# A change to a kernel

A Trainium2 kernel in raw Bass. Each change is traced through the code before it is run; then its result is given, and at the end why.

## The inputs

From the reference program:

~~~python
kernel_name = 'mk_hybrid_d1_jaxref_r8_39ab5f'
~~~

The reference program's inputs, by name, type and shape:

~~~text
L0_attn_a_content: float32 [4, 1024, 128]
L0_attn_a_Wq: float32 [128, 128]
L0_attn_a_Wk: float32 [128, 128]
L0_attn_a_Wv: float32 [128, 128]
L0_attn_b_w_qkv: float32 [384, 128]
L0_attn_b_w_out: float32 [128, 128]
L0_attn_b_b_out: float32 [128]
L0_ffn_router_w: float32 [128, 8]
L0_ffn_expert_bias: float32 [8]
L0_ffn_w1: float32 [8, 128, 128]
L0_ffn_w2: float32 [8, 128, 128]
L0_ffn_w3: float32 [8, 128, 128]
L0_ffn_sw1: float32 [128, 128]
L0_ffn_sw2: float32 [128, 128]
L0_ffn_sw3: float32 [128, 128]
~~~

## The kernel

This version passes the check below. Parts that the changes do not touch are left out, as marked.

~~~python
from contextlib import ExitStack
import numpy as np
import concourse.bass as bass
from concourse import mybir
F32 = mybir.dt.float32
BF16 = mybir.dt.bfloat16
F32R = mybir.dt.float32r
ALU = mybir.AluOpType
ACT = mybir.ActivationFunctionType
AX = mybir.AxisListType
P = 128
B = 4
S = 1024
D = 128
HD = 8
NG = 4
GH = 4
GR = GH * HD
NT = S // P
TILES = B * NT
CHUNK = 512
CT = CHUNK // P
CHUNKS = B * S // CHUNK
HALVES = S // CHUNK
E = 8
# ... lines 26 to 31 left out
SLOTS = 4
# ... lines 33 to 38 left out
UNITS = CT * HALVES * 2
# ... lines 40 to 45 left out
WEIGH_LAG = 2
FILL_AT = 3
# ... lines 48 to 53 stand in the diff
STORES = 3
SCALAR, VECTOR = "read by ScalarE", "read by VectorE"
READER = {"turn": SCALAR, "q": SCALAR, "k": SCALAR, "v": SCALAR, "logits": SCALAR, "h1": SCALAR, "y": SCALAR,
          "exp": SCALAR, "oturn": SCALAR, "omix": SCALAR, "maxima": SCALAR, "sums": SCALAR,
          "qk": VECTOR, "scores": VECTOR, "h3": VECTOR, "mix": VECTOR}
# ... lines 59 to 63 left out
def place(p):
    layer, of_layer = divmod(p, SPANS)
    b, of_batch = divmod(of_layer, NG * HALVES)
    half, g = divmod(of_batch, NG)
    return layer * GROUPS + b * NG + g, half
def span_of(n, half):
    layer, b, g = group_of(n)
    return layer * SPANS + (b * HALVES + half) * NG + g
def group_of(n):
    return n // GROUPS, n % GROUPS // NG, n % NG
def masked_after(n):
    return n < GROUPS
# ... lines 76 to 86 left out
def diagonal(blk):
    n, half = place(blk // NT)
    return masked_after(n) and blk % NT // CT == half
def staged(at, *stages):
    out = {}
    for later, item in stages:
        out.setdefault(at + later, []).append(item)
    return out
def add_side(side, more):
# ... lines 96 to 117 stand in the diff
        add_side(side, prepared(layer, c + h, at + 3 * h))
    at += 3 * width + 10
    add_side(side, chained(layer, c, width, at))
    return side, at + 10
def woven():
    side = {110: [("bweights",)]}
    for c in range(CT, CHUNKS):
# ... lines 125 to 135 stand in the diff
            more, at = routed(3, c + 1 - width, width, at + 8 - 3 * (width - 1))
            add_side(side, more)
            ready += [at] * width
    free = 0
    for chunk, at in enumerate(ready):
        for e in range(NE):
            free = max(free, at)
            if free + 9 >= TOTAL:
                break
            add_side(side, feed_forward(chunk * NE + e, free))
            free += PACE if free < LATE_FROM else LATE_PACE
# ... lines 147 to 153 stand in the diff
    if unit % UNITS == UNITS - 1:
        items.append(("combine", unit // UNITS))
    return items
def attention(side):
    items = []
    for p in range(2 * SPANS):
        add_side(side, {(p + 1) * UNITS + TURN_AT + 1 - LEAD: [("maxima", p)]})
    for step in range(TOTAL):
        blk, part = divmod(step, 2)
        if step % UNITS == 0 and step:
            n, half = place(step // UNITS - 1)
# ... lines 165 to 183 left out
def begun():
    plan = []
# ... lines 186 to 192 left out
    side = {6: [("load", 2)], 16: [("load", 3)], UNITS + TURN_AT + 1: [("maxima", 0)]}
    for unit in range(LEAD):
        plan += side.get(unit, []) + scores_of(unit)
    return plan
# ... lines 197 to 203 stand in the diff
    stages = [[("oturn", c)], [("omix", c), ("oadd", c)], [("stats", 3, c), ("moments", 3, c), ("apply", 3, c)],
              [("turn", 3, c)], [("logits", 3, c)], [("chain", 3, c, 1, k) for k in range(CHAIN)]]
# ... lines 206 to 216 stand in the diff
    return items
def make_plan():
    side = woven()
    items = begun() + attention(side)
# ... lines 221 to 224 left out
class Counts:
    def __init__(self, plan):
        self.uses = {SCALAR: {}, VECTOR: {}}
        self.ring, self.order = {}, []
        self.kind = {}
        for item in plan:
# ... lines 231 to 237 left out
        self.turns, self.scaled, self.chains, chained = {}, {}, {}, 0
        for item in plan:
# ... lines 240 to 243 left out
            if item[0] == "chain":
                _, layer, c, width, k = item
                assert chained % CHAIN == k
# ... lines 247 to 252 stand in the diff
        for item in plan:
            if item[0] == "load":
                slot = item[1] % SLOTS
# ... lines 256 to 261 stand in the diff
        i = self.ring[item] - BANKS
        return self.order[i] if i >= 0 else None
    def added_before(self, item, plan):
        return sum(1 for other in plan[:plan.index(item)] if other[0] in ("gate", "oadd"))
    def nth(self, *item):
        return self.kind[item[0]][item]
    def readers_of_turn(self, t):
        item = next(item for item, k in self.turns.items() if k == t)
        if item[0] == "oturn":
            return [("omix", item[1])]
        _, layer, c = item
# ... lines 273 to 275 left out
def allocate(nc, ctx):
    m = Buffers()
    def sb(name, shape, dt=F32):
        return ctx.enter_context(nc.sbuf_tensor(name, shape, dt))
    m.x = sb("x", [P, TILES * D])
    m.attn = sb("attn", [P, 2, CT * D])
# ... lines 282 to 291 left out
    m.w_hi, m.w_lo = (sb(name, [P, 2, NE, D], F32R) for name in ("w_hi", "w_lo"))
    m.gates = sb("gates", [P, TILES, NE])
# ... lines 294 to 300 stand in the diff
    m.xt = sb("xt", [P, 2, CHUNK])
    m.x_hi, m.x_lo = (sb(name, [P, X_SLOTS, CHUNK], F32R) for name in ("x_hi", "x_lo"))
    m.limbs = sb("limbs", [P, LIMBS, 2 * CHUNK], F32R)
    m.prod_c = sb("prod_c", [P, 2 * CHUNK])
# ... lines 305 to 318 left out
    m.sums = sb("sums", [P, S])
    m.recip = sb("recip", [P, NT, GH, 1])
    m.heads = sb("heads", [P, NT, GH, HD])
# ... lines 322 to 329 left out
    ps_banks = ctx.enter_context(nc.psum_tensor("ps_banks", [P, BANKS, CHUNK], F32))
# ... lines 331 to 335 left out
def signals(nc, ctx):
    s = Buffers()
    def sem(name):
        return ctx.enter_context(nc.semaphore(name))
    s.x_first = [sem(f"x_first{h}") for h in range(HALVES)]
    s.x_loaded = [sem(f"x_loaded{b}") for b in range(B)]
# ... lines 342 to 349 stand in the diff
    s.stored = [sem(f"stored{h}") for h in range(HALVES)]
    s.group_loaded = [sem(f"group_loaded{slot}") for slot in range(SLOTS)]
# ... lines 352 to 360 stand in the diff
    return s
def tile_cols(tile):
    return slice(tile * D, (tile + 1) * D)
def chunk_cols(c):
    return slice(c * CHUNK, (c + 1) * CHUNK)
# ... lines 366 to 376 left out
def sync_program(sp, m, s, a, out, plan, counts):
    def first_loads():
# ... lines 379 to 385 left out
        for dst, src in ((m.w_q[:, 0, 0, :], a["a_wq"]), (m.w_q[:, 1, 0, :], a["a_wk"]), (m.w_v[:, :], a["a_wv"])):
            sp.dma_start(dst, src).then_inc(s.a_weights, DMA)
        for b in range(1, B):
            x_load(b)
        for n, (routed, shared) in enumerate((("w1", "sw1"), ("w3", "sw3"))):
# ... lines 391 to 394 left out
        for dst, src in ((m.w_out[:, :], a["b_wout"]), (m.b_out[:, :], a["b_bias"].partition_broadcast(P)),
                         (m.w_router[:, :], a["router"]), (m.e_bias[:, :], a["e_bias"].partition_broadcast(P))):
            sp.dma_start(dst, src).then_inc(s.other_weights, DMA)
    def b_weights():
        last = ("k", 0, CHUNKS - 1), ("v", 0, CHUNKS - 1)
        for item in last:
            sp.wait_ge(s.filled[READER[item[0]]], counts.use(*item) + 1)
        for dst, src in ((m.w_q[:, 0, 0, :], a["b_wq"]), (m.w_q[:, 1, 0, :], a["b_wk"]),
                         (m.w_q[:, 0, 1, :], a["b_wq_swapped"]), (m.w_q[:, 1, 1, :], a["b_wk_swapped"]),
                         (m.w_v[:, :], a["b_wv"]), (m.rope[:, :, :], a["rope"])):
# ... lines 405 to 416 left out
        layer, b, g = group_of(n)
# ... lines 418 to 422 left out
        for i, dst in enumerate((m.qx, m.kx)):
# ... lines 424 to 428 left out
        n, half = place(p)
# ... lines 430 to 462 left out
def pool_program(pool, m, s, plan, counts):
# ... lines 464 to 480 left out
    def split_weights():
# ... lines 482 to 484 left out
        for n in range(2):
            pool.wait_ge(s.w_high, n + 1)
            pool.tensor_scalar(m.w_hi[:, n, :, :], m.raw_w13[:, n, :, :], 1.0, 0.0, ALU.mult, ALU.add
                               ).then_inc(s.w_high, 1)
            pool.wait_ge(s.w_high, n + 2)
            pool.tensor_tensor(m.w_lo[:, n, :, :], m.raw_w13[:, n, :, :], m.w_hi[:, n, :, :].bitcast(F32),
# ... lines 491 to 508 stand in the diff
        pool.wait_ge(s.product, c + 1)
        pool.tensor_tensor(m.prod_c[:, :], m.prod_c[:, :], m.prod_s[:, :], ALU.add).then_inc(s.rotated, 1)
    def low_limb(layer, c):
        n = counts.nth("store", layer, c)
# ... lines 513 to 523 stand in the diff
        pool.wait_ge(s.split, LIMBS * p + 1)
        pool.tensor_tensor(m.mlimbs[:, 1, :], m.turned_max[:, :], m.mlimbs[:, 0, :].bitcast(F32), ALU.subtract
# ... lines 526 to 554 stand in the diff
            part = m.scaled[:, i % 2, t * D:(t + 1) * D]
            last = pool.tensor_scalar(part, part, m.gates[:, c * CT + t, e:e + 1], 0.0, ALU.mult, ALU.add)
        last.then_inc(s.weighted, 1)
        x = m.x[:, chunk_cols(c)]
        pool.wait_ge(s.weighted, k + 1)
        pool.tensor_tensor(x, x, m.scaled[:, i % 2, :], ALU.add).then_inc(s.added, 1)
# ... lines 561 to 567 stand in the diff
    def add_bias(c):
        x = m.x[:, chunk_cols(c)].rearrange("p (t d) -> p t d", d=D)
# ... lines 570 to 576 stand in the diff
        if kind == "wsplit":
            split_weights()
        elif kind == "moments":
# ... lines 580 to 587 left out
            low_limb(*of)
        elif kind == "maxima":
# ... lines 590 to 597 stand in the diff
            add_gated(*of)
        elif kind == "oadd":
            pool.wait_ge(s.biased, of[0] + 1)
            add_scaled(("omix", *of), of[0])
def scalar_program(act, m, s, plan, counts):
    def take(item):
        act.wait_ge(s.filled[SCALAR], counts.use(*item) + 1)
        return m.banks[counts.bank(*item)]
    def turn(item):
        bank = take(item)
        t = counts.turns[item]
        if t >= 2:
            for reader in counts.readers_of_turn(t - 2):
                act.wait_ge(s.filled[READER[reader[0]]], counts.use(*reader) + 1)
            done = [k for k in counts.turns if k[0] == "turn" and k[1] % 2 and counts.turns[k] <= t - 2]
            if done:
                act.wait_ge(s.x_low, len(done))
        if item[0] == "oturn" or item[1] % 2 == 0:
            act.activation(m.xt[:, t % 2, :], bank, ACT.Copy).then_inc(s.freed[SCALAR], 1)
            return
        layer, c = item[1:]
        act.activation(m.xt[:, t % 2, :], bank, ACT.Copy)
        before = (counts.nth("logits", layer, c) - X_SLOTS + 1) * NE - 1
        if before >= 0:
            act.wait_ge(s.filled[VECTOR], counts.use("h3", before) + 1)
        act.activation(m.x_hi[:, x_slot(counts, layer, c), :], bank, ACT.Copy).then_inc(s.freed[SCALAR], 1)
# ... lines 624 to 629 left out
        bank = take(("qk"[i], 0, c))
        cols = slice(i * CHUNK, (i + 1) * CHUNK)
# ... lines 632 to 639 left out
        bank = take(("v", layer, c)).rearrange("p (t n d h) -> p t n h d", t=CT, n=NG, h=GH)
# ... lines 641 to 647 left out
        bank = take(("exp", blk, k))
# ... lines 649 to 655 left out
    def copy_sums(p):
        act.wait_ge(s.weighed, NT * (p + 1))
        if p >= 2:
            act.wait_ge(s.finished, p - 1)
        act.activation(m.sums[:, p % 2 * CHUNK:(p % 2 + 1) * CHUNK], m.acc, ACT.Copy).then_inc(s.acc_copied, 1)
    def keep_turned_sums(p):
        bank = take(("sums", p))
        act.activation(m.sums[:, p % 2 * CHUNK:(p % 2 + 1) * CHUNK], bank, ACT.Copy).then_inc(s.freed[SCALAR], 1)
    def keep_turned_max(p):
        bank = take(("maxima", p))
        if p:
            act.wait_ge(s.split, LIMBS * p)
        act.activation(m.turned_max[:, :], bank[0:GH * CT, 0:P], ACT.Copy).then_inc(s.freed[SCALAR], 1)
    def keep_logits(layer, c):
        bank = take(("logits", layer, c))
# ... lines 671 to 675 left out
        act.activation(m.logits[:, b % 2, h * CT:(h + 1) * CT, :].rearrange("p t e -> p (t e)"), bank[:, 0:CT * E],
                       ACT.Copy).then_inc(s.freed[SCALAR], 1)
    def chain_exp(layer, c, width):
        i = counts.chains[(layer, c)]
        act.wait_ge(s.step, CHAIN * i + 2)
        act.activation(m.room[:, 0, 0:width * CT, :], m.room[:, 0, 0:width * CT, :], ACT.Exp).then_inc(s.exped, 1)
# ... lines 682 to 688 stand in the diff
                act.wait_ge(s.hidden, k - 1)
            act.activation(m.first[:, k % 2, :], bank, ACT.Copy).then_inc(s.freed[SCALAR], 1)
        else:
            act.activation(m.silu[:, k % 2, :], bank, ACT.Silu).then_inc(s.freed[SCALAR], 1)
    def mixed(item):
        bank = take(item)
# ... lines 695 to 697 left out
        act.activation(m.scaled[:, i % 2, :], bank, ACT.Copy).then_inc(s.freed[SCALAR], 1)
    for item in plan:
        kind, *of = item
        if kind in ("turn", "oturn"):
# ... lines 702 to 704 left out
        elif kind in ("q", "k"):
# ... lines 706 to 722 left out
        elif kind in ("y", "omix"):
            mixed(item)
def vector_program(dve, m, s, plan, counts):
    def take(item):
        dve.wait_ge(s.filled[VECTOR], counts.use(*item) + 1)
        return m.banks[counts.bank(*item)]
    def statistics(layer, c):
# ... lines 730 to 733 left out
        elif layer == 1:
            dve.wait_ge(s.headed, (c + 1) * NG)
# ... lines 736 to 739 left out
        if i >= 2:
            dve.wait_ge(s.rstd_done, i - 1)
        for t in range(CT):
            dve.bn_stats(m.stats[:, i % 2, t, :], m.x[:, tile_cols(c * CT + t)]).then_inc(s.moments, 1)
    def moments(layer, c):
        i = counts.nth("stats", layer, c)
# ... lines 746 to 756 stand in the diff
        n = counts.nth("store", layer, c)
        if use == 0 and i == 0:
            dve.wait_ge(s.low, n)
            if c == 0:
                for h in range(HALVES):
                    dve.wait_ge(s.stored[h], DMA * STORES * n // HALVES)
        if c and use and i == 0:
            dve.wait_ge(s.rotated, c)
        h = c % HALVES
        dst = (m.prod_s if use else m.prod_c)[:, i * CHUNK:(i + 1) * CHUNK]
# ... lines 767 to 773 stand in the diff
        i, half = divmod(unit % UNITS // 2, HALVES)
        col = heads_of(unit)[k] * CT + i
# ... lines 776 to 823 stand in the diff
        else:
            dve.scalar_tensor_tensor(m.hid[:, k % 2, :], m.silu[:, k % 2, :], 2.0, bank, ALU.mult, ALU.mult
                                     ).then_inc(s.freed[VECTOR], 1)
    def add_mixed(k):
        bank = take(("mix", k))
        layer, c, e = ffn_unit(k)
        dve.wait_ge(s.gated, counts.chains[(layer, c)] + 1)
        dve.wait_ge(s.constants, 1)
        dve.wait_ge(s.added, counts.added_before(("mix", k), plan))
# ... lines 833 to 835 left out
        for t in range(CT):
            tile = c * CT + t
            x = m.x[:, tile_cols(tile)]
            last = dve.scalar_tensor_tensor(x, bank[:, t * D:(t + 1) * D], m.gates[:, tile, e:e + 1], x,
                                            ALU.mult, ALU.add)
        last.then_inc(s.mixed, 1)
        dve.wait_ge(s.mixed, i + 1)
        dve.sem_inc(s.freed[VECTOR], 1)
    def chain(layer, c, width, k):
        i = counts.chains[(layer, c)]
        tiles = width * CT
        logits = m.logits[:, c // HALVES % 2, c % HALVES * CT:c % HALVES * CT + tiles, :]
        prob, sel, eq, hot, sel2, hot2 = (m.room[:, n, 0:tiles, :] for n in range(6))
        small, rank = m.small[:, :, 0:tiles], m.rank[:, 0:tiles, :]
        def wide(n):
# ... lines 851 to 857 stand in the diff
            dve.wait_ge(s.other_weights, DMA * 6)
            dve.wait_ge(s.constants, 1)
        if CHAIN * i + k:
            dve.wait_ge(s.step, CHAIN * i + k)
        src, out = (sel, hot) if k < 12 else (sel2, hot2)
        if k == 0:
            done = dve.tensor_reduce(small[:, 0, :], logits, AX.X, ALU.max)
        elif k == 1:
            done = dve.tensor_tensor(prob, logits, wide(0), ALU.subtract)
        elif k == 2:
            done = dve.tensor_reduce(small[:, 1, :], prob, AX.X, ALU.add)
        elif k == 3:
            done = dve.reciprocal(small[:, 1, :], small[:, 1, :])
# ... lines 871 to 875 left out
        elif k in (6, 12):
            done = dve.tensor_reduce(small[:, 2, :], src, AX.X, ALU.max)
        elif k in (7, 13):
            done = dve.tensor_tensor(eq, src, wide(2), ALU.is_equal)
        elif k in (8, 14):
            done = dve.tensor_tensor(eq, eq, rank, ALU.mult)
        elif k in (9, 15):
            done = dve.tensor_reduce(small[:, 3, :], eq, AX.X, ALU.max)
        elif k in (10, 16):
            done = dve.tensor_tensor(out, rank, wide(3), ALU.is_equal)
        elif k == 11:
            done = dve.scalar_tensor_tensor(sel2, hot, -3.0e38, sel, ALU.mult, ALU.add)
        elif k == 17:
            done = dve.tensor_tensor(hot, hot, hot2, ALU.add)
        else:
            done = dve.tensor_tensor(m.gates[:, c * CT:c * CT + tiles, 0:E], hot, prob, ALU.mult)
        done.then_inc(s.step, 1)
# ... lines 893 to 895 left out
    dve.memset(m.acc, 0.0).then_inc(s.acc_cleared, 1)
    for item in plan:
# ... lines 898 to 905 stand in the diff
            rope_product(*of)
        elif kind == "scores":
# ... lines 908 to 916 stand in the diff
        elif kind == "chain":
            chain(*of)
def tensor_program(pe, m, s, plan, counts):
# ... lines 920 to 926 stand in the diff
        pe.wait_ge(s.xn_done, i + 1)
        bank = bank_of(("turn", layer, c))
        for t in range(CT):
            last = pe.transpose(bank[:, t * P:(t + 1) * P], m.xn[:, i % 2, t * P:(t + 1) * P], m.ident[:, :])
        last.then_inc(s.filled[SCALAR], 1)
    def turn_heads(c):
        pe.wait_ge(s.finished, SPANS + (c + 1) * NG)
        bank = bank_of(("oturn", c))
        for t in range(CT):
            last = pe.transpose(bank[:, t * P:(t + 1) * P], m.attn[:, c % 2, t * D:(t + 1) * D], m.ident[:, :])
# ... lines 937 to 949 stand in the diff
    def values(layer, c):
        t = counts.turns[("turn", layer, c)]
        bank = bank_of(("v", layer, c))
        for k in range(CT):
            last = pe.matmul(bank[:, k * D:(k + 1) * D], m.xt[:, t % 2, k * P:(k + 1) * P], m.w_v[:, :],
                             start=True, stop=True, skip_group_check=True)
        last.then_inc(s.filled[SCALAR], 1)
    def scores(unit, k):
        p = unit // UNITS
        n, qhalf = place(p)
        i, half = divmod(unit % UNITS // 2, HALVES)
# ... lines 961 to 967 left out
        pe.matmul(bank_of(("scores", unit, k)), m.qx[rows, n % SLOTS, tile * P:(tile + 1) * P],
                  m.kx[rows, n % SLOTS, half * CHUNK:(half + 1) * CHUNK], start=True, stop=True
                  ).then_inc(s.filled[VECTOR], 1)
    def turn_max(p):
        pe.wait_ge(s.combined, p + 1)
        bank = bank_of(("maxima", p))
        pe.transpose(bank[0:GH * CT, 0:P], m.lowest[:, :], m.ident[:, :]).then_inc(s.filled[SCALAR], 1)
    def turn_sums(p):
        pe.wait_ge(s.acc_copied, p + 1)
        bank = bank_of(("sums", p))
# ... lines 978 to 980 left out
        last.then_inc(s.filled[SCALAR], 1)
    def exponent(blk, k):
        p, j = divmod(blk, NT)
        n, half = place(p)
        h = EXP_HEADS[k]
        rows = slice(TILE_ROWS * h, TILE_ROWS * h + MAXROW + LIMBS)
        if j == 0 and k == 0:
            pe.wait_ge(s.max_loaded, DMA * LIMBS * GH * (p + 1))
        bank = bank_of(("exp", blk, k))
        pe.matmul(bank, m.kx[rows, n % SLOTS, j * P:(j + 1) * P],
                  m.qx[rows, n % SLOTS, half * CHUNK:(half + 1) * CHUNK], start=True, stop=True
                  ).then_inc(s.filled[SCALAR], 1)
# ... lines 993 to 1001 left out
    def weigh(blk, part):
        p, j = divmod(blk, NT)
# ... lines 1004 to 1010 stand in the diff
                pe.wait_ge(s.acc_cleared, 1)
        for k, (kind, q0, q1) in enumerate(pieces_of(n, j, half, part)):
            if kind == "diagonal":
                pe.wait_ge(s.masked, counts.nth("mask", blk) + 1)
            width = HD if kind == "diagonal" else HD + 1
            for h in range(GH):
                w = m.w01[:, :] if kind == "ones" else m.vg[:, b * NT + j, g * GH + h, 0:width]
                src = (m.pdiag[:, counts.nth("mask", blk) % 2, h, :] if kind == "diagonal" else
                       m.probs[:, blk % PROB_SLOTS, h, q0 - half * CHUNK:q1 - half * CHUNK])
                last = pe.matmul(m.acc[32 * h:32 * h + width, q0 - half * CHUNK:q1 - half * CHUNK], w, src,
                                 start=j == 0 and part == 0 and k == 0, stop=j == NT - 1, skip_group_check=True)
        if part:
# ... lines 1023 to 1029 stand in the diff
            last = pe.matmul(bank[:, k * E:(k + 1) * E], m.xt[:, t % 2, k * P:(k + 1) * P], m.w_router[:, :],
                             start=True, stop=True, skip_group_check=True)
        last.then_inc(s.filled[SCALAR], 1)
    def hidden(k, w, dst):
        layer, c, e = ffn_unit(k)
        slot = x_slot(counts, layer, c)
        x_hi, x_lo = m.x_hi[:, slot, :], m.x_lo[:, slot, :]
        for i, (weights, x) in enumerate(((m.w_hi, x_hi), (m.w_hi, x_lo), (m.w_lo, x_hi))):
            last = pe.matmul(dst, weights[:, w, e, :], x, start=i == 0, stop=i == 2)
        return last
    def first_hidden(k):
        layer, c, e = ffn_unit(k)
        pe.wait_ge(s.x_low, counts.nth("logits", layer, c) + 1)
        pe.wait_ge(s.w_split, 2)
        hidden(k, 0, bank_of(("h1", k))).then_inc(s.filled[SCALAR], 1)
    def second_hidden(k):
        hidden(k, 1, bank_of(("h3", k))).then_inc(s.filled[VECTOR], 1)
    def mix_experts(kind, k):
        e = k % NE
# ... lines 1049 to 1055 stand in the diff
            last = pe.matmul(bank[:, t * D:(t + 1) * D], m.hid[:, k % 2, t * P:(t + 1) * P], m.w2[:, e, :],
                             start=True, stop=True, skip_group_check=True)
# ... lines 1058 to 1064 stand in the diff
                             start=True, stop=True, skip_group_check=True)
        last.then_inc(s.filled[SCALAR], 1)
    pe.wait_ge(s.constants, 1)
    for kind, *of in plan:
# ... lines 1069 to 1074 left out
        elif kind in ("q", "k"):
# ... lines 1076 to 1098 left out
        elif kind in ("y", "mix"):
# ... lines 1100 to 1103 left out
    plan = make_plan()
    counts = Counts(plan)
# ... lines 1106 to 1140 left out
    half = HD // 2
# ... lines 1142 to 1158 left out
~~~

## The check

Each version is built for the chip and then run in the instruction-level simulator with its race detector on. The run must end, and the outputs must be finite and agree with the reference within bounds. A version can fail by a data race, a semaphore race, a deadlock, NaN or inf, wrong values, a read of memory that it has not written, or a refusal by the build. The simulator fills memory that was never written with NaN and refuses most reads of bytes that still belong to an earlier tile. The race detector takes semaphore waits and drains, with what follows from them, as order. Queue order serves between TensorE's matmuls and transposes, except in the row-tile case below; on another engine it does not order a compute instruction's write after an earlier compute instruction's read, whatever the distance. It also counts as data races, when nothing orders them, two engines on one PSUM bank and 32-partition quadrant, reads included; two matmuls from different row tiles of one tiling mode into one bank and quadrant; and two Pool instructions in which different Q7 cores both read or both write the same 16 partitions, the cores being counted from each operand's start partition. A wait on an engine's compute instruction covers its earlier compute instructions. Most reads of SBUF or PSUM bytes last written under another tensor's name are refused, padding included.

## Change 1, to the kernel above

~~~diff
--- before.py
+++ after.py
@@ -48,6 +48,7 @@
 LEAD = 30
 TURN_AT = 2
 X_SLOTS = 3
+H3_AT = 3
 PACE, LATE_PACE, LATE_FROM = 7, 5, 800
 CHAIN = 19
 LOADS = 2 * GH
@@ -96,22 +97,23 @@
     for at, items in more.items():
         side.setdefault(at, []).extend(items)
 def projected_a(c, at):
-    return staged(at, (0, ("stats", 0, c)), (1, ("moments", 0, c)), (4, ("apply", 0, c)), (6, ("turn", 0, c)),
+    return staged(at, (0, ("stats", 0, c)), (1, ("moments", 0, c)), (3, ("apply", 0, c)), (6, ("turn", 0, c)),
                   (7, ("q", 0, c)), (9, ("k", 0, c)), (9, ("low", 0, c)), (9, ("store", 0, c)), (11, ("v", 0, c)))
 def projected_b(c, at):
-    return staged(at, (0, ("stats", 2, c)), (1, ("moments", 2, c)), (5, ("apply", 2, c)), (8, ("turn", 2, c)),
+    return staged(at, (0, ("stats", 2, c)), (1, ("moments", 2, c)), (3, ("apply", 2, c)), (8, ("turn", 2, c)),
                   *((10 + 2 * use + i, ("qk", 2, c, use, i)) for use in range(2) for i in range(2)),
                   (14, ("v", 2, c)), (14, ("rotate", 2, c)),
                   (19, ("high", 2, c)), (19, ("low", 2, c)), (19, ("store", 2, c)))
 def prepared(layer, c, at):
-    return staged(at, (0, ("stats", layer, c)), (1, ("moments", layer, c)), (5, ("apply", layer, c)),
+    return staged(at, (0, ("stats", layer, c)), (1, ("moments", layer, c)), (3, ("apply", layer, c)),
                   (8, ("turn", layer, c)), (11, ("logits", layer, c)))
 def chained(layer, c, width, at):
     return staged(at, *((k, ("chain", layer, c, width, k)) for k in range(CHAIN)))
 def mixed_heads(c, at):
     return staged(at, (0, ("oturn", c)), (3, ("omix", c)), (5, ("oadd", c)))
 def feed_forward(k, at):
-    return staged(at, (0, ("h1", k)), (3, ("h3", k)), (4, ("hidden", k)), (7, ("y", k)), (9, ("gate", k)))
+    return staged(at, (0, ("h1", k)), (H3_AT, ("h3", k)), (H3_AT + 1, ("product", k)), (H3_AT + 1, ("hidden", k)),
+                  (7, ("y", k)), (9, ("gate", k)))
 def routed(layer, c, width, at):
     side = {}
     for h in range(width):
@@ -125,11 +127,11 @@
         add_side(side, projected_a(c, 6 + 16 * (c - CT)))
     ready, of_chunk = [], NG * UNITS
     for b in range(B):
-        more, at = routed(1, b * HALVES, HALVES, (b + 1) * HALVES * of_chunk + 11)
+        more, at = routed(1, b * HALVES, HALVES, (b + 1) * HALVES * of_chunk + 13)
         add_side(side, more)
         ready += [at] * HALVES
     for c in range(CHUNKS - 1):
-        at = (CHUNKS + c + 1) * of_chunk + 9
+        at = (CHUNKS + c + 1) * of_chunk + 12
         add_side(side, mixed_heads(c, at))
         width = HALVES if c < CHUNKS // 2 else 1
         if (c + 1) % width == 0:
@@ -147,7 +149,7 @@
         if chunk < CHUNKS:
             add_side(side, projected_b(chunk, free + 14))
     for p in range(2 * SPANS - 1):
-        add_side(side, {(p + 1) * UNITS + 2 * WEIGH_LAG + 3: [("sums", p)]})
+        add_side(side, staged((p + 1) * UNITS + 2 * WEIGH_LAG + 3, (0, ("sums", p)), (2, ("finish", p))))
     return side
 def scores_of(unit):
     items = [("scores", unit, i) for i in range(2)]
@@ -197,7 +199,7 @@
 def ended(done):
     last, p, c = 2 * SPANS * NT, 2 * SPANS - 1, CHUNKS - 1
     items = [("weigh", blk, part) for blk in range(last - WEIGH_LAG, last) for part in range(2)]
-    items += [("copy", p), ("sums", p)]
+    items += [("copy", p), ("sums", p), ("finish", p)]
     units = list(range(done, 2 * LAYER_UNITS))
     late = len(units) - NE
     assert late > 2
@@ -206,11 +208,11 @@
     side = {}
     for i, stage in enumerate(stages):
         add_side(side, {1 + i * (late - 1) // len(stages): stage})
-    items += [("h1", done), ("h3", done)]
+    items += [("h1", done), ("h3", done), ("product", done)]
     for i, k in enumerate(units):
         items += side.get(i, [])
         if i + 1 < len(units):
-            items += [("h1", k + 1), ("h3", k + 1)]
+            items += [("h1", k + 1), ("h3", k + 1), ("product", k + 1)]
         items.append(("mix", k))
         if k % NE == NE - 1:
             items.append(("out", k % LAYER_UNITS // NE))
@@ -247,6 +249,12 @@
                 for h in range(width):
                     self.chains[(layer, c + h)] = chained // CHAIN
                 chained += 1
+        self.read = {SCALAR: {}, VECTOR: {}}
+        for item in plan:
+            held = ("h3", *item[1:]) if item[0] == "product" else item
+            if held[0] in READER and item[0] != "h3":
+                read = self.read[READER[held[0]]]
+                read[held] = len(read)
         added = [("y" if item[0] == "gate" else "omix", *item[1:]) for item in plan if item[0] in ("gate", "oadd")]
         assert added == list(self.scaled)
         self.loads_of_slot = {}
@@ -256,6 +264,8 @@
                 self.loads_of_slot[item[1]] = sum(1 for k in self.loads_of_slot if k % SLOTS == slot) + 1
     def use(self, *item):
         return self.uses[READER[item[0]]][item]
+    def freed(self, *item):
+        return self.read[READER[item[0]]][item]
     def bank(self, *item):
         return self.ring[item] % BANKS
     def held_by(self, *item):
@@ -294,7 +304,7 @@
     m.stats = sb("stats", [P, 2, CT, 6])
     m.mv = sb("mv", [P, 2, CT, 2])
     m.shifted = sb("shifted", [P, 2, CT])
-    m.mean = sb("mean", [P, TILES])
+    m.lower = sb("lower", [P, 2, CT])
     m.rstd = sb("rstd", [P, TILES])
     m.expo = sb("expo", [P, CT])
     m.xn = sb("xn", [P, 2, CHUNK])
@@ -342,8 +352,8 @@
     s.a_weights, s.raw_weights, s.b_weights, s.other_weights = (
         sem(f"{k}_weights") for k in ("a", "raw", "b", "other"))
     s.cleared, s.constants, s.w_high, s.w_split = (sem(k) for k in ("cleared", "constants", "w_high", "w_split"))
-    s.moments, s.stats_done, s.stats_kept, s.shifted, s.rstd_done, s.xn_done = (
-        sem(k) for k in ("moments", "stats_done", "stats_kept", "shifted", "rstd_done", "xn_done"))
+    s.moments, s.stats_done, s.shifted, s.rstd_done, s.xn_done = (
+        sem(k) for k in ("moments", "stats_done", "shifted", "rstd_done", "xn_done"))
     s.filled = {SCALAR: sem("filled_scalar"), VECTOR: sem("filled_vector")}
     s.freed = {SCALAR: sem("freed_scalar"), VECTOR: sem("freed_vector")}
     s.x_low, s.product, s.rotated, s.high, s.low = (sem(k) for k in ("x_low", "product", "rotated", "high", "low"))
@@ -352,9 +362,9 @@
     s.combined, s.split, s.max_loaded = (sem(k) for k in ("combined", "split", "max_loaded"))
     s.masked, s.weighed, s.acc_copied, s.acc_cleared = (
         sem(k) for k in ("masked", "weighed", "acc_copied", "acc_cleared"))
-    s.inverted, s.headed = (sem(k) for k in ("inverted", "headed"))
+    s.inverted, s.finished, s.headed = (sem(k) for k in ("inverted", "finished", "headed"))
     s.hidden, s.added, s.mixed = (sem(k) for k in ("hidden", "added", "mixed"))
-    s.finished, s.weighted = sem("finished"), sem("weighted")
+    s.weighted = sem("weighted")
     s.biased = sem("biased")
     s.step, s.exped, s.gated = (sem(k) for k in ("step", "exped", "gated"))
     s.put = sem("put")
@@ -491,18 +501,31 @@
                                ALU.subtract).then_inc(s.w_split, 1)
     def deviations(layer, c):
         i = counts.nth("stats", layer, c)
-        pool.wait_ge(s.stats_kept, i + 1)
+        pool.wait_ge(s.stats_done, (i + 1) * CT)
         if i >= 2:
             pool.wait_ge(s.rstd_done, i - 1)
         pool.tensor_scalar(m.shifted[:, i % 2, :], m.mv[:, i % 2, :, 1], EPS, 0.0, ALU.add, ALU.add
                            ).then_inc(s.shifted, 1)
-        pool.wait_ge(s.shifted, i + 1)
+        pool.tensor_scalar(m.lower[:, i % 2, :], m.mv[:, i % 2, :, 0], -1.0, 0.0, ALU.mult, ALU.add
+                           ).then_inc(s.shifted, 1)
+        pool.wait_ge(s.shifted, 2 * (i + 1))
         pool.tensor_tensor(m.rstd[:, c * CT:(c + 1) * CT], m.shifted[:, i % 2, :], m.expo[:, :], ALU.pow
                            ).then_inc(s.rstd_done, 1)
+    def apply(layer, c):
+        n, i = counts.nth("apply", layer, c), counts.nth("stats", layer, c)
+        pool.wait_ge(s.rstd_done, i + 1)
+        if n >= 2:
+            turned = [item for item in counts.turns if item[0] == "turn"][n - 2]
+            pool.wait_ge(s.filled[SCALAR], counts.use(*turned) + 1)
+        for t in range(CT):
+            tile = c * CT + t
+            last = pool.tensor_scalar(m.xn[:, n % 2, t * P:(t + 1) * P], m.x[:, tile_cols(tile)],
+                                      m.lower[:, i % 2, t:t + 1], m.rstd[:, tile:tile + 1], ALU.add, ALU.mult)
+        last.then_inc(s.xn_done, 1)
     def low_of_x(layer, c):
         slot = x_slot(counts, layer, c)
         t = counts.turns[("turn", layer, c)]
-        pool.wait_ge(s.freed[SCALAR], counts.use("turn", layer, c) + 1)
+        pool.wait_ge(s.freed[SCALAR], counts.freed("turn", layer, c) + 1)
         pool.tensor_tensor(m.x_lo[:, slot, :], m.xt[:, t % 2, :], m.x_hi[:, slot, :].bitcast(F32),
                            ALU.subtract).then_inc(s.x_low, 1)
     def rotate(layer, c):
@@ -513,11 +536,11 @@
         high, low = limb_slot(m, layer, c)
         pool.wait_ge(s.high, n + 1)
         if layer == 0:
-            pool.wait_ge(s.freed[SCALAR], counts.use("k", layer, c) + 1)
+            pool.wait_ge(s.freed[SCALAR], counts.freed("k", layer, c) + 1)
         source = m.prod_c[:, :] if layer else whole_qk(m, c)
         pool.tensor_tensor(low, source, high.bitcast(F32), ALU.subtract).then_inc(s.low, 1)
     def split_max(p):
-        pool.wait_ge(s.freed[SCALAR], counts.use("maxima", p) + 1)
+        pool.wait_ge(s.freed[SCALAR], counts.freed("maxima", p) + 1)
         if p:
             pool.wait_ge(s.max_loaded, DMA * LIMBS * GH * p)
         pool.tensor_scalar(m.mlimbs[:, 0, :], m.turned_max[:, :], 1.0, 0.0, ALU.mult, ALU.add).then_inc(s.split, 1)
@@ -526,29 +549,40 @@
                            ).then_inc(s.split, 1)
     def mask(blk):
         d = counts.nth("mask", blk)
-        pool.wait_ge(s.freed[SCALAR], counts.use("exp", blk, GH - 1) + 1)
+        pool.wait_ge(s.freed[SCALAR], counts.freed("exp", blk, GH - 1) + 1)
         if d >= 2:
             earlier = [item for item in counts.kind["mask"]][d - 2][1]
             pool.wait_ge(s.weighed, earlier + 1)
         at = blk % CT * P
         pool.tensor_tensor(m.pdiag[:, d % 2, :, :], m.probs[:, blk % PROB_SLOTS, :, at:at + P],
                            m.causal[:, :].unsqueeze(1).to_broadcast([P, GH, P]), ALU.mult).then_inc(s.masked, 1)
-    def add_heads(p):
+    def finish(p):
         n, half = place(p)
         _, b, g = group_of(n)
-        cols = m.x[:, chunk_cols(b * HALVES + half)].rearrange("p (t d) -> p t d", t=CT)[:, :, g * GR:(g + 1) * GR]
-        heads = m.heads[:, p % 2 * CT:(p % 2 + 1) * CT, :, :]
-        pool.wait_ge(s.finished, p + 1)
-        pool.tensor_tensor(cols, cols, heads.rearrange("p t h d -> p t (h d)"), ALU.add).then_inc(s.headed, 1)
+        c, turn = b * HALVES + half, slice(p % 2 * CT, (p % 2 + 1) * CT)
+        src = m.sums[:, p % 2 * CHUNK:(p % 2 + 1) * CHUNK].rearrange("p (t h r) -> p t h r", t=CT, h=GH)
+        if masked_after(n):
+            dst = m.heads[:, turn, :, :]
+        else:
+            if c >= 2:
+                pool.wait_ge(s.filled[SCALAR], counts.use("oturn", c - 2) + 1)
+            dst = m.attn[:, c % 2, :].rearrange("p (t n h d) -> p t n h d", t=CT, n=NG, h=GH)[:, :, g, :, :]
+        pool.wait_ge(s.inverted, p + 1)
+        pool.tensor_tensor(dst, src[:, :, :, 0:HD], m.recip[:, turn, :, :].to_broadcast([P, CT, GH, HD]), ALU.mult
+                           ).then_inc(s.finished, 1)
+        if masked_after(n):
+            cols = m.x[:, chunk_cols(c)].rearrange("p (t d) -> p t d", t=CT)[:, :, g * GR:(g + 1) * GR]
+            pool.wait_ge(s.finished, p + 1)
+            pool.tensor_tensor(cols, cols, dst.rearrange("p t h d -> p t (h d)"), ALU.add).then_inc(s.headed, 1)
     def first_into_hidden(k):
-        pool.wait_ge(s.freed[VECTOR], counts.use("h3", k) + 1)
-        pool.wait_ge(s.freed[SCALAR], counts.use("h1", k) + 1)
+        pool.wait_ge(s.freed[VECTOR], counts.freed("h3", k) + 1)
+        pool.wait_ge(s.freed[SCALAR], counts.freed("h1", k) + 1)
         pool.tensor_tensor(m.hid[:, k % 2, :], m.hid[:, k % 2, :], m.first[:, k % 2, :], ALU.mult
                            ).then_inc(s.hidden, 1)
     def add_gated(k):
         layer, c, e = ffn_unit(k)
         i = counts.scaled[("y", k)]
-        pool.wait_ge(s.freed[SCALAR], counts.use("y", k) + 1)
+        pool.wait_ge(s.freed[SCALAR], counts.freed("y", k) + 1)
         pool.wait_ge(s.gated, counts.chains[(layer, c)] + 1)
         pool.wait_ge(s.added, i)
         for t in range(CT):
@@ -561,7 +595,7 @@
     def add_scaled(item, c):
         i = counts.scaled[item]
         x = m.x[:, chunk_cols(c)]
-        pool.wait_ge(s.freed[SCALAR], counts.use(*item) + 1)
+        pool.wait_ge(s.freed[SCALAR], counts.freed(*item) + 1)
         if i:
             pool.wait_ge(s.added, i)
         pool.tensor_tensor(x, x, m.scaled[:, i % 2, :], ALU.add).then_inc(s.added, 1)
@@ -570,7 +604,7 @@
         pool.wait_ge(s.added, counts.scaled[("y", (c + 1) * NE - 1)] + 1)
         pool.wait_ge(s.other_weights, DMA * 6)
         pool.wait_ge(s.xn_done, counts.nth("apply", 2, c) + 1)
-        pool.wait_ge(s.stats_kept, counts.nth("stats", 2, c) + 1)
+        pool.wait_ge(s.stats_done, (counts.nth("stats", 2, c) + 1) * CT)
         pool.tensor_tensor(x, x, m.b_out[:, :].unsqueeze(1).to_broadcast([P, CT, D]), ALU.add).then_inc(s.biased, 1)
     clear()
     for kind, *of in plan:
@@ -590,8 +624,10 @@
             split_max(*of)
         elif kind == "mask":
             mask(*of)
-        elif kind == "sums" and masked_after(place(*of)[0]):
-            add_heads(*of)
+        elif kind == "apply":
+            apply(*of)
+        elif kind == "finish":
+            finish(*of)
         elif kind == "hidden":
             first_into_hidden(*of)
         elif kind == "gate":
@@ -682,7 +718,7 @@
     def keep_first(k):
         bank = take(("h1", k))
         if k >= 2:
-            act.wait_ge(s.freed[VECTOR], counts.use("h3", k - 2) + 1)
+            act.wait_ge(s.freed[VECTOR], counts.freed("h3", k - 2) + 1)
         if ("hidden", k) in counts.kind["hidden"]:
             act.activation(m.silu[:, k % 2, :], bank, ACT.Tanh, scale=0.5)
             if k >= 2:
@@ -746,11 +782,6 @@
         dve.wait_ge(s.moments, (i + 1) * CT)
         for t in range(CT):
             dve.bn_aggr(m.mv[:, i % 2, t, :], m.stats[:, i % 2, t, :]).then_inc(s.stats_done, 1)
-        dve.wait_ge(s.stats_done, (i + 1) * CT)
-        applied = [item for item in counts.kind["apply"] if item[2] == c and item[1] < layer]
-        if applied:
-            dve.wait_ge(s.xn_done, counts.nth(*applied[-1]) + 1)
-        dve.tensor_copy(m.mean[:, c * CT:(c + 1) * CT], m.mv[:, i % 2, :, 0]).then_inc(s.stats_kept, 1)
     def rope_product(layer, c, use, i):
         bank = take(("qk", layer, c, use, i))
         dve.wait_ge(s.b_weights, DMA * 6)
@@ -767,7 +798,7 @@
         dve.tensor_tensor(dst, bank, m.rope[:, use, h * CHUNK:(h + 1) * CHUNK], ALU.mult
                           ).then_inc(s.freed[VECTOR], 1)
         if use and i:
-            dve.wait_ge(s.freed[VECTOR], counts.use("qk", layer, c, use, i) + 1)
+            dve.wait_ge(s.freed[VECTOR], counts.freed("qk", layer, c, use, i) + 1)
             dve.sem_inc(s.product, 1)
     def take_max(unit, k):
         bank = take(("scores", unit, k))
@@ -776,48 +807,25 @@
         dve.tensor_reduce(m.negmax[:, unit // UNITS % 2, half, col:col + 1], bank, AX.X, ALU.max, negate=True
                           ).then_inc(s.freed[VECTOR], 1)
     def combine(p):
-        dve.wait_ge(s.freed[VECTOR], counts.use("scores", (p + 1) * UNITS - 1, 1) + 1)
+        dve.wait_ge(s.freed[VECTOR], counts.freed("scores", (p + 1) * UNITS - 1, 1) + 1)
         if p:
             dve.wait_ge(s.filled[SCALAR], counts.use("maxima", p - 1) + 1)
         dve.tensor_tensor(m.lowest[:, :], m.negmax[:, p % 2, 0, :], m.negmax[:, p % 2, 1, :], ALU.min
                           ).then_inc(s.combined, 1)
-    def apply(layer, c):
-        i = counts.nth("apply", layer, c)
-        dve.wait_ge(s.rstd_done, counts.nth("stats", layer, c) + 1)
-        if i >= 2:
-            turned = [item for item in counts.turns if item[0] == "turn"][i - 2]
-            dve.wait_ge(s.filled[SCALAR], counts.use(*turned) + 1)
-        for t in range(CT):
-            tile = c * CT + t
-            last = dve.tensor_scalar(m.xn[:, i % 2, t * P:(t + 1) * P], m.x[:, tile_cols(tile)],
-                                     m.mean[:, tile:tile + 1], m.rstd[:, tile:tile + 1], ALU.subtract, ALU.mult)
-        last.then_inc(s.xn_done, 1)
-    def finish(p):
-        n, half = place(p)
-        _, b, g = group_of(n)
+    def invert(p):
         turn = slice(p % 2 * CT, (p % 2 + 1) * CT)
-        dve.wait_ge(s.freed[SCALAR], counts.use("sums", p) + 1)
+        dve.wait_ge(s.freed[SCALAR], counts.freed("sums", p) + 1)
+        if p >= 2:
+            dve.wait_ge(s.finished, p - 1)
         src = m.sums[:, p % 2 * CHUNK:(p % 2 + 1) * CHUNK].rearrange("p (t h r) -> p t h r", t=CT, h=GH)
         dve.reciprocal(m.recip[:, turn, :, :], src[:, :, :, HD:HD + 1]).then_inc(s.inverted, 1)
-        dve.wait_ge(s.inverted, p + 1)
-        if masked_after(n):
-            if p >= 2:
-                dve.wait_ge(s.headed, p - 1)
-            dst = m.heads[:, turn, :, :]
-        else:
-            c = b * HALVES + half
-            if c >= 2:
-                dve.wait_ge(s.filled[SCALAR], counts.use("oturn", c - 2) + 1)
-            dst = m.attn[:, c % 2, :].rearrange("p (t n h d) -> p t n h d", t=CT, n=NG, h=GH)[:, :, g, :, :]
-        dve.tensor_tensor(dst, src[:, :, :, 0:HD], m.recip[:, turn, :, :].to_broadcast([P, CT, GH, HD]), ALU.mult
-                          ).then_inc(s.finished, 1)
     def gated_hidden(k):
         bank = take(("h3", k))
         if k >= 2:
             tail = ("mix", k - 2) in counts.kind["mix"]
             done = ("mix", k - 2) if tail else ("y", k - 2)
             dve.wait_ge(s.filled[READER[done[0]]], counts.use(*done) + 1)
-        dve.wait_ge(s.freed[SCALAR], counts.use("h1", k) + 1)
+        dve.wait_ge(s.freed[SCALAR], counts.freed("h1", k) + 1)
         if ("hidden", k) in counts.kind["hidden"]:
             dve.scalar_tensor_tensor(m.hid[:, k % 2, :], m.silu[:, k % 2, :], 1.0, bank, ALU.add, ALU.mult
                                      ).then_inc(s.freed[VECTOR], 1)
@@ -851,7 +859,7 @@
             return small[:, n, :].unsqueeze(2).to_broadcast([P, tiles, E])
         if k == 0:
             last = ("logits", layer, c + width - 1)
-            dve.wait_ge(s.freed[SCALAR], counts.use(*last) + 1)
+            dve.wait_ge(s.freed[SCALAR], counts.freed(*last) + 1)
         if k == 2:
             dve.wait_ge(s.exped, i + 1)
         if k == 5:
@@ -898,8 +906,6 @@
         kind, *of = item
         if kind == "stats":
             statistics(*of)
-        elif kind == "apply":
-            apply(*of)
         elif kind == "moments":
             moments(*of)
         elif kind == "qk":
@@ -908,9 +914,9 @@
             take_max(*of)
         elif kind == "combine":
             combine(*of)
-        elif kind == "sums":
-            finish(*of)
-        elif kind == "h3":
+        elif kind == "finish":
+            invert(*of)
+        elif kind == "product":
             gated_hidden(*of)
         elif kind == "mix":
             add_mixed(*of)
@@ -920,7 +926,7 @@
     def bank_of(item):
         holder = counts.held_by(*item)
         if holder:
-            pe.wait_ge(s.freed[READER[holder[0]]], counts.use(*holder) + 1)
+            pe.wait_ge(s.freed[READER[holder[0]]], counts.freed(*holder) + 1)
         return m.banks[counts.bank(*item)]
     def turn(layer, c):
         i = counts.nth("apply", layer, c)
@@ -937,13 +943,13 @@
         last.then_inc(s.filled[SCALAR], 1)
     def queries_keys(layer, c, use, i):
         t = counts.turns[("turn", layer, c)]
-        pe.wait_ge(s.freed[SCALAR], counts.use("turn", layer, c) + 1)
+        pe.wait_ge(s.freed[SCALAR], counts.freed("turn", layer, c) + 1)
         pe.wait_ge(s.b_weights, DMA * 6)
         pe.matmul(bank_of(("qk", layer, c, use, i)), m.w_q[:, i, use, :], m.xt[:, t % 2, :], start=True, stop=True
                   ).then_inc(s.filled[VECTOR], 1)
     def query_or_key(i, c):
         t = counts.turns[("turn", 0, c)]
-        pe.wait_ge(s.freed[SCALAR], counts.use("turn", 0, c) + 1)
+        pe.wait_ge(s.freed[SCALAR], counts.freed("turn", 0, c) + 1)
         pe.wait_ge(s.a_weights, DMA * 3)
         pe.matmul(bank_of(("qk"[i], 0, c)), m.w_q[:, i, 0, :], m.xt[:, t % 2, :], start=True, stop=True
                   ).then_inc(s.filled[SCALAR], 1)
@@ -1004,7 +1010,7 @@
         n, half = place(p)
         _, b, g = group_of(n)
         if part == 0:
-            pe.wait_ge(s.freed[SCALAR], counts.use("exp", blk, GH - 1) + 1)
+            pe.wait_ge(s.freed[SCALAR], counts.freed("exp", blk, GH - 1) + 1)
             if j == 0 and blk:
                 pe.wait_ge(s.acc_copied, p)
             if blk == 0:
@@ -1023,7 +1029,7 @@
             last.then_inc(s.weighed, 1)
     def router(layer, c):
         t = counts.turns[("turn", layer, c)]
-        pe.wait_ge(s.freed[SCALAR], counts.use("turn", layer, c) + 1)
+        pe.wait_ge(s.freed[SCALAR], counts.freed("turn", layer, c) + 1)
         pe.wait_ge(s.other_weights, DMA * 6)
         bank = bank_of(("logits", layer, c))
         for k in range(CT):
@@ -1049,7 +1055,7 @@
         if ("hidden", k) in counts.kind["hidden"]:
             pe.wait_ge(s.hidden, k + 1)
         else:
-            pe.wait_ge(s.freed[VECTOR], counts.use("h3", k) + 1)
+            pe.wait_ge(s.freed[VECTOR], counts.freed("h3", k) + 1)
         pe.wait_ge(s.other_weights, DMA * 6)
         bank = bank_of((kind, k))
         for t in range(CT):
@@ -1058,7 +1064,7 @@
         last.then_inc(s.filled[READER[kind]], 1)
     def mix_heads(c):
         t = counts.turns[("oturn", c)]
-        pe.wait_ge(s.freed[SCALAR], counts.use("oturn", c) + 1)
+        pe.wait_ge(s.freed[SCALAR], counts.freed("oturn", c) + 1)
         bank = bank_of(("omix", c))
         for k in range(CT):
             last = pe.matmul(bank[:, k * D:(k + 1) * D], m.xt[:, t % 2, k * P:(k + 1) * P], m.w_out[:, :],
~~~

### Trace

1. The diff, in order.
- `H3_AT = 3`. `apply` moves to +3 in all stagings. A `product` item follows `h3` by one step, with `hidden` after it. `routed` starts at +13 and `mixed_heads` at +12. A `finish` item comes 2 steps after `sums`.
- `ended`: `finish` after `sums`, `product` after `h3`.
- `Counts.read`/`freed`: indices for `s.freed`, in reading order.
- Buffers: `m.mean` [P,32] goes, `m.lower` [P,2,4] comes. Semaphore `stats_kept` goes.
- Pool: `deviations` also writes `lower`; `apply` and the multiply of `finish` arrive from VectorE.
- VectorE: keeps the reciprocal as `invert`, and `gated_hidden` runs on `product`.
- All waits on `s.freed` use `counts.freed`.

2. Freed counts. Does each index match an increment? VectorE increments `freed[VECTOR]` at `qk`, `scores`, `product` and `mix`. `read` maps `product` to `("h3", k)` and skips `h3` itself, so the order is VectorE's own. TensorE still fills at `h3`, and `take` still uses fill order `use`. ScalarE items have no second item, so read order equals plan order. The indices agree.

3. Bank ring: the h3 bank is freed a step later. TensorE at ring position h3+BANKS waits for `product`; VectorE must not need later scores before that. A step adds 2 scores and about 2 exps, so about 4 fills plus side items. h1(k+1) comes at +7 or +5 and y(k-1) at 0 or +2, neither in the gap 3 to 4. Side fills such as a qk, a sums, a maxima, a turn or logits can join, likely too few in one gap for a scores to wait on this bank. The step body and the value of BANKS are left out; printed lines show no cycle.

4. `deviations(i)`. `stats_done >= 4(i+1)` covers all bn_aggr. `shifted` rises by 2 per trip: i=0 waits for 2, i=1 for 4, i=15 for 32, each the full total, and Pool is the only incrementer. Reuse of `mv[i%2]`: `statistics` waits `rstd_done >= i-1`. That pow ran after both reads of `mv`, since it waited on `shifted`. `stats[i%2]` is covered by the same wait, as Pool had waited for `stats_done` first.

5. `lower[i%2]`: `deviations(i)` overwrites what `apply(i-2)` reads, both on Pool, with no direct wait on `xn_done`; `rstd_done >= i-1` is earlier than that apply. Is there a chain? Once TensorE runs `turn(i-2)` it has waited on `xn_done`, and any later scores filled carries this to VectorE, then through `stats_done` to Pool. That needs moments(i) after the turn at a(i-2)+8 plus a scores item. UNITS=16, so 64 steps per chunk. With NE taken as 9 (8 experts plus the shared one), layer-1 starts are 141,144; 269,272; 397,400; 525,528. First ready is 157+10=167; nine units at pace 7 give 230, so layer 2 begins at 244, then 307, 372, 435, 500, 563, 628, 691. Layer 3: 657,660, 785,788, 852, 916, 980. No three lie within 9 steps. For layer 0, spacing is 16 for c>=4, and `low(i-2)` waits for `freed("k")`, which follows the turn. The first four chunks are placed in left-out lines of `begun`; if packed 3 steps apart this would be open. It stays a risk.

6. `apply` on Pool. Values: mv0 times -1, then x + (-mean), times rstd: same result. Two [P,1] float32 scalars share a dtype, as the Trainium skill's page on VectorE scalar operands asks of that engine; for Pool it does not say, but Pool already takes a pointer scalar from `m.gates`. `rstd_done >= i+1` covers `lower` and `rstd`. It also covers `x`: the pow followed bn_stats, which followed the `added`/`headed` waits. `xn[n%2]` waits for the filled turn n-2, and apply and turn orders agree since all offsets are alike within each layer mix above.

7. Who writes `x` after `apply` reads it? Gate adds wait on `gated`, which goes through chain, logits, turn and `xn_done`. `add_bias` waits on `xn_done` and all of `stats_done`. VectorE's `add_mixed` waits on `gated`. Head adds come after q/k filled from that turn. The `add_bias` call site is left out; it has to follow apply(2,c) in Pool's own stream, and nothing printed says otherwise.

8. The removed mean wait: `rstd` of chunk c is rewritten two layers on, hundreds of steps after its apply, beyond many scores chains. That closes.

9. `finish(p)`. VectorE `invert(p)` waits for `freed("sums",p)` and `finished >= p-1`; the latter covers the read of `recip` by finish(p-2). Pool waits `inverted >= p+1`, which also brings ScalarE's write of `sums`. ScalarE `copy_sums(p)` waits `finished >= p-1`, now Pool's read of both sums and recip.

10. `heads[p%2]` lost `dve.wait_ge(s.headed, p - 1)`. Does the multiply of p=2 overwrite what the add of p=0 may be reading? In finish(1) Pool waits `finished >= 2`, on a multiply issued after the add of p=0; a wait covers earlier instructions. So p=2 is ordered, likewise p=31 through p=30. From p=32 the target is `attn`, guarded by `oturn` c-2.

11. Plan order. The last finish for chunk c is at 64(c+1)+9. A batch's stats start at 128(b+1)+13, after `headed` can reach (c+1)*4. Layer-2 oturn is at +12, after +9. copy(p) needs finish(p-2), about a span earlier. In the tail, product(k+1) waits for mix(k-1), already placed. `headed` and `finished` each have one incrementing engine.

12. Pool operands: all lie in SBUF and start at partition 0, so the Q7 split is alike; three free dims or fewer, with a broadcast as in `mask`. Space shrinks.

13. Weighing: no certain fault. The riskiest new access is `lower[i%2]` in the unseen opening, closed elsewhere by `low_limb`'s wait on `freed("k")` and the scores chain; next is the reuse of `heads`, closed by `pool.wait_ge(s.finished, p + 1)` of the previous span. A pass is the forecast, with a race on `lower` as the main alternative.

Verdict before the run: it passes the check (chance of passing: 72 in 100).

### Result

The version passed the check. It also gave the right result on a Trainium2 chip.

## Why change 1 passed

A near version failed with a data race:

~~~text
PsumBankConflict: PSUM bank conflict (core 0): PE WRITE(ps_banks) and the earlier DVE READ(ps_banks) both use PSUM bank 1, partitions 0-31, and nothing orders them: the earlier instruction is DVE instruction #521 and engine PE is only synchronized with DVE instructions through #518.
[cut]
~~~

From that version to this one (the hunks that bear on the fault; 18 others are left out):

~~~diff
--- before.py
+++ after.py
@@ -250,4 +250,10 @@
                     self.chains[(layer, c + h)] = chained // CHAIN
                 chained += 1
+        self.read = {SCALAR: {}, VECTOR: {}}
+        for item in plan:
+            held = ("h3", *item[1:]) if item[0] == "product" else item
+            if held[0] in READER and item[0] != "h3":
+                read = self.read[READER[held[0]]]
+                read[held] = len(read)
         added = [("y" if item[0] == "gate" else "omix", *item[1:]) for item in plan if item[0] in ("gate", "oadd")]
         assert added == list(self.scaled)
@@ -259,4 +265,6 @@
     def use(self, *item):
         return self.uses[READER[item[0]]][item]
+    def freed(self, *item):
+        return self.read[READER[item[0]]][item]
     def bank(self, *item):
         return self.ring[item] % BANKS
@@ -919,5 +927,5 @@
         holder = counts.held_by(*item)
         if holder:
-            pe.wait_ge(s.freed[READER[holder[0]]], counts.use(*holder) + 1)
+            pe.wait_ge(s.freed[READER[holder[0]]], counts.freed(*holder) + 1)
         return m.banks[counts.bank(*item)]
     def turn(layer, c):
~~~

VectorE now empties the `h3` bank at `product`, one step after TensorE fills it, while `scores` reads come in between. So VectorE's reads no longer follow the order of the fills. `s.freed[VECTOR]` counts reads in VectorE's own order. `held = ("h3", *item[1:]) if item[0] == "product" else item` and `read[held] = len(read)` number them that way, and TensorE waits with `counts.freed(*holder) + 1` before it refills a bank.

The near version waited with `counts.use(*holder) + 1`, the fill index. A `scores` bank filled after `h3` but read before it raises the semaphore in its place. The count is then met while the `h3` read is pending. The message shows this: TensorE writes bank 1, synchronised with DVE only through #518, while the reader is #521. That #521 is a `product` read is likely; the message does not name the item.

The rule comes from the code: a counting wait must use the index of the increment that it needs. The PSUM skill page adds that a TensorE write against a VectorE read of one bank and quadrant raises `PSUM_COLLISION` and can return wrong data. The near version on a chip: not run. In the earlier passing kernel VectorE read the bank at `h3` itself, so both orders agreed.

The trace in hindsight. The forecast was right. Step 2 decided it: `read` maps `product` to the `h3` key and follows VectorE's order.

Step 8 is false: "`rstd` of chunk c is rewritten two layers on, hundreds of steps after". The columns `c * CT:(c + 1) * CT` carry no layer, so the next layer rewrites them; the shortest printed distance, with NE taken as 9, is 244 - 141 = 103 steps. Its conclusion stands.

Steps 3 and 5 rest on left-out lines: BANKS, the step body, the value of NE and the opening in `begun`. Step 7 rests on the unseen `add_bias` call. The result settles the doubts about a bank cycle, about `lower` in the opening and about Pool's two pointer scalars.

To carry over. When a change moves a bank's read later than other reads on the same engine, check that every wait on the shared freed semaphore uses the reader's order of increments, not the order of fills.
